# Semaphore waits at the start of the attention and feed-forward loops: some dropped, two completion counters given a starting credit

A Trainium2 kernel in raw Bass, reviewed for correctness before it was run.

## The reference

~~~python
import numpy as np
import jax
import jax.numpy as jnp
def _softmax(x, axis=-1):
    return jax.nn.softmax(x, axis=axis)
def _gelu(x):
    return jax.nn.gelu(x, approximate=True)
def _silu(x):
    return jax.nn.silu(x)
def _sigmoid(x):
    return jax.nn.sigmoid(x)
def _layernorm(x, axis=-1, eps=1e-05):
    m = jnp.mean(x, axis=axis, keepdims=True)
    v = jnp.var(x, axis=axis, keepdims=True)
    return (x - m) / jnp.sqrt(v + eps)
def _scatter_add(tgt, idx, src, axis=0):
    return tgt.at[idx].add(src)
def _segment_sum(src, seg, n):
    return jax.ops.segment_sum(src, seg, n)
kernel_name = 'mk_adaln_d1_jaxref_r2_8aa7f7'
def setup_inputs(seed: int=0):
    np.random.seed(seed)
    _w = jnp.asarray
    def _L0_attn_setup():
        import jax, jax.numpy as jnp
        import numpy as np
        B, S, E, H = (2, 1024, 1024, 16)
        D = E // H
        key = jax.random.key(seed)
        ks = jax.random.split(key, 5)
        scale = 0.02
        return {'x': jax.random.normal(ks[0], (B, S, E), dtype=jnp.float32), 'Wq': jax.random.normal(ks[1], (E, E), dtype=jnp.float32) * scale, 'Wk': jax.random.normal(ks[2], (E, E), dtype=jnp.float32) * scale, 'Wv': jax.random.normal(ks[3], (E, E), dtype=jnp.float32) * scale, 'Wo': jax.random.normal(ks[4], (E, E), dtype=jnp.float32) * scale, 'bo': jnp.zeros((E,), dtype=jnp.float32)}
    _L0_attn_in = _L0_attn_setup()
    def _L0_ffn_setup():
        import jax, jax.numpy as jnp
        import numpy as np
        K = 2
        SCALING = 16.0 / 16.0
        key = jax.random.key(seed)
        ks = jax.random.split(key, 7)
        B, T, D, O, E, R = (2, 2048, 1024, 1024, 8, 16)
        return {'x': jax.random.normal(ks[0], (B, T, D), dtype=jnp.float32), 'W': jax.random.normal(ks[1], (O, D), dtype=jnp.float32) * (1.0 / np.sqrt(D)), 'b': jax.random.normal(ks[2], (O,), dtype=jnp.float32) * 0.02, 'lora_A': jax.random.normal(ks[3], (E, R, D), dtype=jnp.float32) * (1.0 / np.sqrt(D)), 'lora_B': jax.random.normal(ks[4], (E, O, R), dtype=jnp.float32) * 0.02, 'gate_w': jax.random.normal(ks[5], (E, D), dtype=jnp.float32) * 0.02, 'gate_b': jax.random.normal(ks[6], (E,), dtype=jnp.float32) * 0.02}
    _L0_ffn_in = _L0_ffn_setup()
    _L0_c = _w((lambda *s: np.random.randn(*s).astype(np.float32) * 0.05)(4, 1024))
    _L0_wmod = _w((lambda *s: np.random.randn(*s).astype(np.float32) * 0.05)(1024, 6 * 1024) * 1024 ** (-0.5))
    _d = {'L0_attn_x': _L0_attn_in['x'], 'L0_attn_Wq': _L0_attn_in['Wq'], 'L0_attn_Wk': _L0_attn_in['Wk'], 'L0_attn_Wv': _L0_attn_in['Wv'], 'L0_attn_Wo': _L0_attn_in['Wo'], 'L0_attn_bo': _L0_attn_in['bo'], 'L0_ffn_W': _L0_ffn_in['W'], 'L0_ffn_b': _L0_ffn_in['b'], 'L0_ffn_lora_A': _L0_ffn_in['lora_A'], 'L0_ffn_lora_B': _L0_ffn_in['lora_B'], 'L0_ffn_gate_w': _L0_ffn_in['gate_w'], 'L0_ffn_gate_b': _L0_ffn_in['gate_b'], 'L0_c': _L0_c, 'L0_wmod': _L0_wmod}
    _x0 = _d['L0_attn_x']
    _d['L0_attn_x'] = jax.random.normal(jax.random.fold_in(jax.random.key(seed), 1), (4, 1024, 1024), dtype=_x0.dtype)
    del _x0
    return _d
def reference(L0_attn_x, L0_attn_Wq, L0_attn_Wk, L0_attn_Wv, L0_attn_Wo, L0_attn_bo, L0_ffn_W, L0_ffn_b, L0_ffn_lora_A, L0_ffn_lora_B, L0_ffn_gate_w, L0_ffn_gate_b, L0_c, L0_wmod):
    def _L0_attn_ref(x, Wq, Wk, Wv, Wo, bo):
        import jax, jax.numpy as jnp
        import numpy as np
        B, S, E, H = (2, 1024, 1024, 16)
        D = E // H
        b, s, e = x.shape
        def split_heads(t):
            return t.reshape(b, s, H, D).transpose(0, 2, 1, 3)
        q = split_heads(x @ Wq.T)
        k = split_heads(x @ Wk.T)
        v = split_heads(x @ Wv.T)
        scores = jnp.einsum('bhqd,bhkd->bhqk', q, k)
        causal = jnp.tril(jnp.ones((s, s), dtype=bool))
        scores = jnp.where(causal, scores, -jnp.inf)
        attn = jax.nn.softmax(scores / jnp.sqrt(jnp.float32(D)), axis=-1)
        ctx = jnp.einsum('bhqk,bhkd->bhqd', attn, v)
        ctx = ctx.transpose(0, 2, 1, 3).reshape(b, s, e)
        return ctx @ Wo.T + bo
    def _L0_ffn_ref(x, W, b, lora_A, lora_B, gate_w, gate_b):
        import jax, jax.numpy as jnp
        import numpy as np
        K = 2
        SCALING = 16.0 / 16.0
        orig_shape = x.shape
        D = orig_shape[-1]
        O = W.shape[0]
        x_flat = x.reshape(-1, D)
        base = x_flat @ W.T + b
        logits = x_flat @ gate_w.T + gate_b
        topk_logits, topk_idx = jax.lax.top_k(logits, K)
        gates = jax.nn.softmax(topk_logits, axis=-1)
        xA = jnp.einsum('nd,erd->ner', x_flat, lora_A)
        delta_all = jnp.einsum('ner,eor->neo', xA, lora_B)
        delta_topk = jnp.take_along_axis(delta_all, topk_idx[:, :, None], axis=1)
        lora_update = jnp.sum(delta_topk * gates[:, :, None], axis=1)
        out = base + SCALING * lora_update
        return out.reshape(*orig_shape[:-1], O)
    x = L0_attn_x
    mod = (_silu(L0_c) @ L0_wmod).reshape(L0_c.shape[0], 6, 1, -1)
    sa, ca, ga, sb, cb, gb = (mod[:, 0], mod[:, 1], mod[:, 2], mod[:, 3], mod[:, 4], mod[:, 5])
    ga = (2 * (ga >= 0) - 1) * jnp.maximum(jnp.abs(ga), 0.25)
    gb = (2 * (gb >= 0) - 1) * jnp.maximum(jnp.abs(gb), 0.25)
    h = _layernorm(x, axis=-1) * (1 + ca) + sa
    x = x + ga * _L0_attn_ref(h, L0_attn_Wq, L0_attn_Wk, L0_attn_Wv, L0_attn_Wo, L0_attn_bo)
    h = _layernorm(x, axis=-1) * (1 + cb) + sb
    x = x + gb * _L0_ffn_ref(h, L0_ffn_W, L0_ffn_b, L0_ffn_lora_A, L0_ffn_lora_B, L0_ffn_gate_w, L0_ffn_gate_b)
    return x
_drawn_inputs = setup_inputs
def setup_inputs(seed=0):
    import zlib
    import numpy as np
    out = dict(_drawn_inputs(seed))
    spreads = {'L0_attn_bo': (0.0, 1.046)}
    factors = {'L0_attn_Wq': 8.0,
     'L0_attn_Wk': 8.0,
     'L0_attn_Wv': 5.798,
     'L0_attn_Wo': 5.807,
     'L0_ffn_b': 37.982,
     'L0_ffn_lora_A': 4.06,
     'L0_ffn_lora_B': 4.047,
     'L0_ffn_gate_w': 4.643,
     'L0_ffn_gate_b': 43.445}
    for name, (base, spread) in spreads.items():
        noise = np.random.default_rng([zlib.crc32(name.encode()), seed]).standard_normal(out[name].shape)
        drawn = base * np.exp(spread * noise) if base else spread * noise
        out[name] = jnp.asarray(drawn.astype(out[name].dtype))
    for name, factor in factors.items():
        out[name] = (out[name] * factor).astype(out[name].dtype)
    return out
~~~

## The kernel before

This version passed the check below.

Parts that the change does not touch are left out, as marked.

~~~python
from contextlib import ExitStack
import concourse.bass as bass
from concourse import mybir
F32 = mybir.dt.float32
F32R = mybir.dt.float32r
BF16 = mybir.dt.bfloat16
I32 = mybir.dt.int32
U32 = mybir.dt.uint32
ALU = mybir.AluOpType
ACT = mybir.ActivationFunctionType
AX = mybir.AxisListType
P = 128
B, S, E = 4, 1024, 1024
H = 16
D = E // H
KT = E // P
TT = S // P
PAIRS = H // 2
NE, R = 8, 16
NAG = NE * R + NE
HALF = 512
EPS = 1e-5
QSCALE = D ** -0.5
MASKED = -3.0e38
RSQRT_MAGIC = 0x5F3759DF
NEWTON = 4
UNITS = 2 * TT
def unit_chunks(u):
    t = u % TT
    return [(k0, min(4, t + 1 - k0)) for k0 in range(0, t + 1, 4)]
CHUNK0 = [sum(len(unit_chunks(v)) for v in range(u)) for u in range(UNITS + 1)]
CHUNKS = CHUNK0[UNITS]
GROUPS = UNITS // 2
ZUNITS = 6
ZMM = KT * 3
SLOTS = UNITS + 3
ZPARTS = 3
# ... lines 38 to 54 left out
STAT_STEPS = 10 + 4 * NEWTON
def modulation_phase(nc, cT, wmod, mod_cols, identf, gate_rows):
    CH = 6 * E // HALF
    RING = 3
    with ExitStack() as ctx:
        def sb(name, shape, dt=F32):
            return ctx.enter_context(nc.sbuf_tensor(name, shape, dt))
        def sem(name):
            return ctx.enter_context(nc.semaphore(name))
# ... lines 64 to 70 left out
        psM = ctx.enter_context(nc.psum_tensor("psM", [P, 2, HALF], F32))
        psMT = ctx.enter_context(nc.psum_tensor("psMT", [P, 4, KT, B], F32))
        c_loaded = sem("c_loaded")
        w_loaded = [sem(f"w_loaded{i}") for i in range(RING)]
        exp_done, dve_chain = sem("m_exp_done"), sem("m_dve_chain")
        silu_ready, ident_zeroed, ident_ready = sem("silu_ready"), sem("ident_zeroed"), sem("ident_ready")
        row_ready, row_copied = sem("row_ready"), sem("row_copied")
# ... lines 78 to 92 left out
        @block.gpsimd
        def _(pool):
            pool.memset(identf[:, :], 0.0).then_inc(ident_zeroed, 1)
            pool.wait_ge(ident_zeroed, 1)
            pool.affine_select(out=identf[:, :], in_=identf[:, :], compare_op=ALU.not_equal, fill=1.0,
                               base=0, pattern=[[-1, P]], channel_multiplier=1).then_inc(ident_ready, 1)
        @block.scalar
        def _(act):
            act.wait_ge(c_loaded, 16)
            act.activation(c_exp[:, :, :], c_in[:, :, :], ACT.Exp, scale=-1.0).then_inc(exp_done, 1)
            for n in range(CH):
                act.wait_ge(row_ready, n + 1)
# ... lines 105 to 125 left out
        def _(dve):
            chain = [0]
            def step(ins):
                chain[0] += 1
                ins.then_inc(dve_chain, 1)
                dve.wait_ge(dve_chain, chain[0])
            dve.wait_ge(exp_done, 1)
            step(dve.tensor_scalar(c_exp[:, :, :], c_exp[:, :, :], 1.0, None, ALU.add))
            step(dve.reciprocal(c_exp[:, :, :], c_exp[:, :, :]))
# ... lines 135 to 148 left out
def attention_phase(nc, x, wqkv, mod_cols, identf, ctxT, nb=B):
    with ExitStack() as ctx:
        def sb(name, shape, dt=F32):
            return ctx.enter_context(nc.sbuf_tensor(name, shape, dt))
        def sem(name):
            return ctx.enter_context(nc.semaphore(name))
# ... lines 155 to 166 left out
        W = [sb("W_hi", [P, 3, KT, P], F32R), sb("W_lo", [P, 3, KT, P], F32R)]
        W_in = sb("W_in", [P, 2, KT, P])
        PT = [[sb(f"PT_{part}{g}", [P, 6 + 2 * g, 2 * P], F32R) for part in ("hi", "lo")] for g in range(2)]
        Pb = sb("Pb", [P, 2, S])
        Zs = sb("Zs", [P, HALF])
        ctxs = sb("ctxs", [P, S])
        ctx_lo = sb("ctx_lo", [D, 2 * P])
        hn = [Zs, sb("hn1", [P, HALF])]
        ident16, mask16 = sb("ident16", [P, P], BF16), sb("mask16", [P, P], BF16)
        one = sb("one", [P, 1])
        negmax, rowsum, rinv = sb("negmax", [P, UNITS]), sb("rowsum", [P, UNITS]), sb("rinv", [P, UNITS])
        st, dm = sb("st", [P, TT, 4, 3]), sb("dm", [P, TT, 4])
        mean, rstd, var, hvar, rtmp = [sb(n, [P, TT]) for n in ("mean", "rstd", "var", "hvar", "rtmp")]
        modb = sb("modb", [P, 2, KT])
        def psum(name, shape):
            return ctx.enter_context(nc.psum_tensor(name, shape, F32))
# ... lines 183 to 185 left out
        psZ = psum("psZ", [P, HALF])
        scores_done, max_done, exp_done, norm_done, rinv_done = (
            sem("scores_done"), sem("max_done"), sem("exp_done"), sem("norm_done"), sem("rinv_done"))
        tp_done, pthi_done, ptlo_done = sem("tp_done"), sem("pthi_done"), sem("ptlo_done")
        pv_done, ctxlo_done, ctx_done, ctx_out = sem("pv_done"), sem("ctxlo_done"), sem("ctx_done"), sem("ctx_out")
        z_done, zs_done, qkhi_done, qklo_done, qx_done = (
            sem("z_done"), sem("zs_done"), sem("qkhi_done"), sem("qklo_done"), sem("qx_done"))
# ... lines 193 to 206 left out
        def run(eng, layer_norm, step, before_last=lambda b: None):
            layer_norm(0)
            step(None, (0, 0), 1, True)
            def batch(b, last):
# ... lines 211 to 219 left out
                if not last:
                    layer_norm(b + 1)
                    step(None, (4 * b + 4, 0), 1, True)
            if nb > 1:
                with eng.Fori(0, nb - 1) as b:
                    batch(b, False)
            batch(nb - 1, True)
        block = ctx.enter_context(nc.Block())
        @block.sync
        def _(sp):
# ... lines 230 to 235 left out
            def load_x(b):
                xt = x.rearrange("b (t p) e -> b p t e", p=P)
                if not (isinstance(b, int) and b == 0):
                    sp.wait_ge(ctx_done, b * (PAIRS * GROUPS) - GROUPS)
                for half in range(2):
                    sp.dma_start(xn[:, 4 * half:4 * half + 4, :],
                                 (xt[b] if isinstance(b, int) else xt[bass.ds(b, 1)].rearrange("o p t e -> (o p) t e"))
                                 [:, 4 * half:4 * half + 4, :]).then_inc(x_in[half], 16)
            def step(att, proj, wnext, prefetch):
# ... lines 245 to 247 left out
                        load_w(nxt(proj), wnext, 0)
                    sp.wait_ge(qklo_done, val(proj, 8, 4))
                    sp.dma_start(Qx[par][0:D, :, :].bitcast(F32), Qs[par][D:P, :, :].bitcast(F32)).then_inc(qx_done, 16)
                    sp.dma_start(Qx[par][D:P, :, :].bitcast(F32), Qs[par][0:D, :, :].bitcast(F32)).then_inc(qx_done, 16)
                    if prefetch:
                        load_w(nxt(proj), wnext, 1)
                        load_w(nxt(proj), wnext, 2)
                if att is not None:
                    sp.wait_ge(ctx_done, val(att, GROUPS, GROUPS))
                    h, k = att
                    n = h * 2 + k
                    sp.dma_start((ctxT[n:n + 1] if isinstance(n, int) else ctxT[bass.ds(n, 1)])
                                 .rearrange("o p t -> (o p) t"), ctxs[:, :]).then_inc(ctx_out, 16)
            load_x(0)
            for part in range(3):
                load_w((0, 0), 0, part)
            run(sp, lambda b: None, step, before_last=load_x)
            sp.wait_ge(ctx_out, 16 * nb * PAIRS)
        @block.gpsimd
        def _(pool):
            pool.memset(ident16[:, :], 0.0).then_inc(consts_a, 1)
            pool.memset(mask16[:, :], 0.0).then_inc(consts_a, 1)
            pool.memset(one[:, :], 1.0).then_inc(consts_a, 1)
            pool.wait_ge(consts_a, 3)
            pool.affine_select(out=ident16[:, :], in_=ident16[:, :], compare_op=ALU.not_equal, fill=1.0,
                               base=0, pattern=[[-1, P]], channel_multiplier=1).then_inc(consts_ready, 1)
            pool.affine_select(out=mask16[:, :], in_=mask16[:, :], compare_op=ALU.is_ge, fill=MASKED,
                               base=0, pattern=[[-1, P]], channel_multiplier=1).then_inc(consts_ready, 1)
            def split_w(hk, part):
                n = 3 * hk[1] + part
                pool.wait_ge(w_in[n % 2], hk[0] * 48 + 16 * (n // 2 + 1))
                if not (isinstance(hk[0], int) and hk == (0, 0)):
                    pool.wait_ge(z_done, val(prev(hk), ZUNITS, 2 * part + 2))
                pool.tensor_tensor(out=W[0][:, part, :, :], in0=W_in[:, n % 2, :, :],
                                   in1=one[:, 0:1].rearrange("p (a b) -> p a b", a=1).broadcast_to([P, KT, P]),
                                   op=ALU.mult).then_inc(whi_done, 1)
                pool.wait_ge(whi_done, val(hk, 3, part + 1))
                pool.tensor_tensor(out=W[1][:, part, :, :], in0=W_in[:, n % 2, :, :],
                                   in1=W[0][:, part, :, :].bitcast(F32), op=ALU.subtract).then_inc(w_ready, 1)
            for part in range(3):
                split_w((0, 0), part)
            def step(att, proj, wnext, prefetch):
                if proj is not None and prefetch:
                    for part in range(3):
                        split_w(nxt(proj), part)
            run(pool, lambda b: None, step)
        @block.tensor
        def _(pe):
            def scores(att, u):
                par, head, t = att[1] % 2, u // TT, u % TT
                if u == 0:
                    pe.wait_ge(qklo_done, val(att, 8, 8))
                    pe.wait_ge(qx_done, val(att, 32, 32))
                pe.wait_ge(exp_done, val(att, UNITS, u - 1))
                for half in range(t // 4 + 1):
                    c0 = half * HALF
                    n = min(HALF, (t + 1) * P - c0)
                    diagonal = half == t // 4
                    out, keys = psS[u % 2][:, c0:c0 + n], Ks[par][:, head, c0:c0 + n]
                    q = slice(t * P, (t + 1) * P)
                    pe.matmul(out, Qs[par][:, head, q], keys, start=True, stop=False)
                    last = pe.matmul(out, Qx[par][:, head, q], keys, start=False, stop=not diagonal)
                    if diagonal:
                        last = pe.matmul(psS[u % 2][:, t * P:(t + 1) * P], ident16[:, :], mask16[:, :],
                                         start=False, stop=True)
                last.then_inc(scores_done, 1)
            def transposes(att, u):
                pe.wait_ge(norm_done, val(att, UNITS, u + 1))
                for n, (k0, nk) in enumerate(unit_chunks(u), CHUNK0[u]):
                    pe.wait_ge(ptlo_done, val(att, CHUNKS, n - 1))
                    for i in range(nk):
                        last = pe.transpose(psT[n % 2][:, i * P:(i + 1) * P],
                                            Pb[:, u % 2, (k0 + i) * P:(k0 + i + 1) * P], identf[:, :])
                    last.then_inc(tp_done, 1)
            def context(att, g, v_seen):
                par, head, gg = att[1] % 2, g // 4, g % 4
                pe.wait_ge(ptlo_done, val(att, CHUNKS, CHUNK0[2 * g + 2]))
                pe.wait_ge(ctx_done, val(att, GROUPS, g))
                pe.wait_ge(vlo_done, v_seen)
                hi, lo = PT[gg % 2]
                for k in range(2 * gg + 2):
                    q = slice(P if k == 2 * gg + 1 else 0, 2 * P)
                    v = Vs[par][:, head, k, :]
                    pe.matmul(psPV[:, q], v, hi[:, k, q], start=k == 0, stop=False)
                    last = pe.matmul(psPV[:, q], v, lo[:, k, q], start=False, stop=k == 2 * gg + 1)
                last.then_inc(pv_done, 1)
            def project(proj, first, unit, part):
                which, half = unit // 2, unit % 2
                if part == 0:
                    pe.wait_ge(zs_done, val(proj, ZUNITS, unit))
                    if half == 0:
                        pe.wait_ge(w_ready, val(proj, 3, which + 1))
                mms = [(k, a, b) for k in range(KT) for a, b in ((0, 0), (0, 1), (1, 0))]
                lo, hi = part * ZMM // ZPARTS, (part + 1) * ZMM // ZPARTS
                for i in range(lo, hi):
# ... lines 343 to 347 left out
            def v_transposes(proj, half, ctx_seen):
                pe.wait_ge(zs_done, val(proj, ZUNITS, 5 + half))
                pe.wait_ge(ctx_done, ctx_seen)
                pe.wait_ge(vlo_done, val(proj, 2, half))
                for i in range(4):
                    last = pe.transpose(psPV[:, i * P:(i + 1) * P], Zs[:, i * P:(i + 1) * P], identf[:, :])
                last.then_inc(vt_done, 1)
            def layer_norm(b):
                pe.wait_ge(ptlo_done, b * (PAIRS * CHUNKS))
                for half in range(2):
                    pe.wait_ge(xnorm_done, b * TT + 4 * half + 4)
# ... lines 359 to 365 left out
            def step(att, proj, wnext, prefetch):
# ... lines 367 to 369 left out
                for j in range(SLOTS):
                    if att is not None:
                        if j < UNITS:
                            scores(att, j)
                        if 2 <= j < UNITS + 2:
                            transposes(att, j - 2)
                        if j >= 4 and j % 2 == 0:
# ... lines 377 to 380 left out
                            context(att, g, seen)
                    if proj is not None:
                        if j < ZPARTS * ZUNITS:
                            project(proj, att is None, j // ZPARTS, j % ZPARTS)
                        if j in (15, 18):
                            half = (j - 15) // 3
                            v_transposes(proj, half, val(proj, GROUPS, 0) if att is None or half
                                         else val(att, GROUPS, 6))
            pe.wait_ge(consts_ready, 2)
            run(pe, layer_norm, step)
        @block.scalar
        def _(act):
            def pt_hi(att, u):
                g = u // 2
                hi = PT[g % 2][0]
                for n, (k0, nk) in enumerate(unit_chunks(u), CHUNK0[u]):
                    act.wait_ge(tp_done, val(att, CHUNKS, n + 1))
                    act.wait_ge(pv_done, val(att, GROUPS, g - 1))
                    q = (u % 2) * P
                    act.activation(hi[:, k0:k0 + nk, q:q + P],
                                   psT[n % 2][:, 0:nk * P].rearrange("p (k q) -> p k q", q=P), ACT.Copy
                                   ).then_inc(pthi_done, 1)
            def exps(att, u):
                n = (u % TT + 1) * P
                act.wait_ge(max_done, val(att, UNITS, u + 1))
                if u >= 2:
                    act.wait_ge(tp_done, val(att, CHUNKS, CHUNK0[u - 1]))
                act.activation(Pb[:, u % 2, 0:n], psS[u % 2][:, 0:n], ACT.Exp, bias=negmax[:, u:u + 1],
                               accum_out=rowsum[:, u:u + 1]).then_inc(exp_done, 1)
            def context_lo(att, g):
                act.wait_ge(pv_done, val(att, GROUPS, g + 1))
                act.wait_ge(ctx_done, val(att, GROUPS, g))
                act.activation(ctx_lo[:, :], psPV[D:P, 0:2 * P], ACT.Copy).then_inc(ctxlo_done, 1)
            def copy_z(proj, unit):
                act.wait_ge(z_done, val(proj, ZUNITS, unit + 1))
                if unit == 0:
                    act.wait_ge(vt_done, val(proj, 2, 0))
                elif unit == 5:
                    act.wait_ge(vt_done, val(proj, 2, 1))
                else:
                    act.wait_ge(qklo_done, val(proj, 8, 2 * unit))
                act.activation(Zs[:, :], psZ[:, :], ACT.Copy).then_inc(zs_done, 1)
            def qk_hi(proj, unit):
                par, c = proj[1] % 2, slice((unit % 2) * HALF, (unit % 2 + 1) * HALF)
                dst = (Qs if unit < 2 else Ks)[par]
                act.wait_ge(zs_done, val(proj, ZUNITS, unit + 1))
                for head in range(2):
                    rows = slice(head * D, (head + 1) * D)
                    act.activation(dst[rows, head, c], Zs[rows, :], ACT.Copy, scale=QSCALE if unit < 2 else 1.0
# ... lines 430 to 446 left out
            def step(att, proj, wnext, prefetch):
                for j in range(SLOTS):
                    if att is not None:
                        if 2 <= j < UNITS + 2:
                            pt_hi(att, j - 2)
                        if j < UNITS:
                            exps(att, j)
                        if j >= 4 and j % 2 == 0:
# ... lines 455 to 464 left out
        def _(dve):
            def row_max(att, u):
                dve.wait_ge(scores_done, val(att, UNITS, u + 1))
                dve.tensor_reduce(negmax[:, u:u + 1], psS[u % 2][:, 0:(u % TT + 1) * P], AX.X, ALU.max,
                                  negate=True).then_inc(max_done, 1)
            def invert(att, u):
                dve.wait_ge(exp_done, val(att, UNITS, u + 1))
                dve.reciprocal(rinv[:, u:u + 1], rowsum[:, u:u + 1]).then_inc(rinv_done, 1)
            def normalize(att, u):
                n = (u % TT + 1) * P
                dve.wait_ge(rinv_done, val(att, UNITS, u + 1))
                dve.tensor_scalar(Pb[:, u % 2, 0:n], Pb[:, u % 2, 0:n], rinv[:, u:u + 1], None, ALU.mult
                                  ).then_inc(norm_done, 1)
            def pt_lo(att, u):
                hi, lo = PT[(u // 2) % 2]
                for n, (k0, nk) in enumerate(unit_chunks(u), CHUNK0[u]):
                    dve.wait_ge(pthi_done, val(att, CHUNKS, n + 1))
                    q = (u % 2) * P
                    dve.tensor_tensor(lo[:, k0:k0 + nk, q:q + P],
                                      psT[n % 2][:, 0:nk * P].rearrange("p (k q) -> p k q", q=P),
                                      hi[:, k0:k0 + nk, q:q + P].bitcast(F32), ALU.subtract
                                      ).then_inc(ptlo_done, 1)
            def context_sum(att, g):
                head, gg = g // 4, g % 4
                dve.wait_ge(ctxlo_done, val(att, GROUPS, g + 1))
                if g == 0:
                    dve.wait_ge(ctx_out, val(att, 16, 0))
                dve.tensor_tensor(ctxs[head * D:(head + 1) * D, gg * 2 * P:(gg + 1) * 2 * P],
                                  psPV[0:D, 0:2 * P], ctx_lo[:, :], ALU.add).then_inc(ctx_done, 1)
            def qk_lo(proj, unit):
                par, c = proj[1] % 2, slice((unit % 2) * HALF, (unit % 2 + 1) * HALF)
                dst = (Qs if unit < 2 else Ks)[par]
                for head in range(2):
                    rows, other = slice(head * D, (head + 1) * D), slice((1 - head) * D, (2 - head) * D)
                    dve.wait_ge(qkhi_done, val(proj, 8, 2 * unit + head + 1))
                    if unit < 2:
                        ins = dve.scalar_tensor_tensor(out=dst[other, head, c], in0=Zs[rows, :], scalar=QSCALE,
                                                       in1=dst[rows, head, c].bitcast(F32), op0=ALU.mult,
                                                       op1=ALU.subtract)
                    else:
                        ins = dve.tensor_tensor(dst[other, head, c], Zs[rows, :], dst[rows, head, c].bitcast(F32),
                                                ALU.subtract)
                    ins.then_inc(qklo_done, 1)
            def v_lo(proj, half):
# ... lines 509 to 539 left out
            def step(att, proj, wnext, prefetch):
                for j in range(SLOTS):
                    if att is not None:
                        if 1 <= j < UNITS + 1:
                            invert(att, j - 1)
                        if j < UNITS:
                            row_max(att, j)
                        if 1 <= j < UNITS + 1:
                            normalize(att, j - 1)
                        if 2 <= j < UNITS + 2:
                            pt_lo(att, j - 2)
                        if j >= 4 and j % 2 == 0:
                            context_sum(att, (j - 4) // 2)
                    if proj is not None:
                        if j % 3 == 0 and 3 <= j <= 12:
                            qk_lo(proj, j // 3 - 1)
                        if j in (15, 18):
                            v_lo(proj, (j - 15) // 3)
            run(dve, layer_norm, step)
def feed_forward_phase(nc, x, ctxT, gate_rows, mod_cols, identf, wo, w, ag, lb, bo, bw, gate_b, out, nb=B):
    tiles = nb * TT
    with ExitStack() as ctx:
        def sb(name, shape, dt=F32):
            return ctx.enter_context(nc.sbuf_tensor(name, shape, dt))
        def sem(name):
            return ctx.enter_context(nc.semaphore(name))
        def split_pair(name, shape):
            hi = sb(name + "_hi", shape, F32R)
            at = nc.sbuf_base
            sb(name + "_bytes", shape)
            lo = nc.alloc_sbuf_tensor_at(name + "_lo", shape, F32R, offset=at)
            return hi, lo, nc.alloc_sbuf_tensor_at(name + "_in", shape, F32, offset=at)
        Wo_hi, Wo_lo, Wo_in = split_pair("Wo", [P, KT, E])
        Ww_hi, Ww_lo, Ww_in = split_pair("Ww", [P, KT, E])
        AG_hi, AG_lo, AG_in = split_pair("AG", [P, KT, NAG])
        LB_hi, LB_lo, LB_in = split_pair("LB", [P, E])
# ... lines 576 to 582 left out
        bo_b, bw_b, gate_bb = sb("bo_b", [P, E]), sb("bw_b", [P, E]), sb("gate_bb", [P, NE])
        yb = sb("yb", [P, E])
        xa = sb("xa", [P, P])
        xaT_hi, xaT_lo = sb("xaT_hi", [P, P], F32R), sb("xaT_lo", [P, P], F32R)
# ... lines 587 to 593 left out
        def psum(name, shape):
            return ctx.enter_context(nc.psum_tensor(name, shape, F32))
# ... lines 596 to 607 left out
        x1_chain, xn_done, xt_done, aff_done, h2hi_done, h2lo_done, modb_done = (
            sem("x1_chain"), sem("xn2_done"), sem("xt_done"), sem("aff_done"), sem("h2hi_done"),
            sem("h2lo_done"), sem("modb2_done"))
        ag_done, xa_copied, gap_done, e2_done, gate_chain, xa_done = (
            sem("ag_done"), sem("xa_copied"), sem("gap_done"), sem("e2_done"), sem("gate_chain"), sem("xa_done"))
        xat_done, xathi_done, xatlo_done, f_done, pf_free, yb_done, y_done = (
            sem("xat_done"), sem("xathi_done"), sem("xatlo_done"), sem("f_done"), sem("pf_free"),
            sem("yb_done"), sem("y_done"))
        block = ctx.enter_context(nc.Block())
        def val(t, per, n):
# ... lines 618 to 626 left out
        def run(eng, head, body, tail):
            head()
            def batch(b, last):
# ... lines 630 to 637 left out
                else:
                    body((m, 1), b, b + 1)
            if nb > 1:
                with eng.Fori(0, nb - 1) as b:
                    batch(b, False)
            batch(nb - 1, True)
        def new_batch(t, b, b2):
            return b2 is not b
        @block.sync
        def _(sp):
# ... lines 648 to 660 left out
                sp.dma_start(dst[:, :], src.broadcast_to([P, E])).then_inc(s, 16)
            load_ctx((0, 0), 0, 0)
            for k in range(KT):
                sp.dma_start(Wo_in[:, k, :], wo[:, k, :]).then_inc(wo_in[k], 16)
            for dst, src in ((bo_b, bo), (bw_b, bw)):
                sp.dma_start(dst[:, :], src.broadcast_to([P, E])).then_inc(rows_in, 16)
            sp.dma_start(gate_bb[:, :], gate_b.broadcast_to([P, NE])).then_inc(rows_in, 16)
            load_x((0, 0))
            load_gate(0, 0, ga, ga_in)
            load_gate(0, 1, gb, gb_in)
            for i in range(2):
                sp.dma_start(Ww_in[:, 4 * i:4 * i + 4, :], w[:, 4 * i:4 * i + 4, :]).then_inc(ww_in[i], 16)
            sp.dma_start(AG_in[:, :, :], ag).then_inc(aglb_in, 16)
            sp.dma_start(LB_in[:, :], lb).then_inc(aglb_in, 16)
            load_ctx((0, 1), 0, 1)
            load_x((0, 1))
            def store(t):
                sp.wait_ge(y_done, val(t, 1, 1))
                n = number(t)
                dst = of[n] if isinstance(n, int) else of[bass.ds(n, 1)].rearrange("o p e -> (o p) e")
                sp.dma_start(dst, xt[:, t[1] % 2, :]).then_inc(out_done[t[1] % 2], 16)
            def body(t, b, b2, ahead=None):
                b3, tile = ahead
                if b3 is not None:
                    sp.wait_ge(clo_done, val(t, 1, 1))
                    load_ctx(add(t, 2), b3, tile)
                if ahead_gate(t, b, b2, ahead):
                    sp.wait_ge(x1_done, val(t, 1, 1))
                    load_gate(b + 1, 0, ga, ga_in)
                store(t)
                if new_batch(t, b, b2):
                    sp.wait_ge(yb_done, val(t, 1, 1))
                    load_gate(b2, 1, gb, gb_in)
                if b3 is not None:
                    sp.wait_ge(out_done[t[1] % 2], uses(t))
# ... lines 696 to 698 left out
            def batch(b, last):
# ... lines 700 to 707 left out
                else:
                    body((m, 1), b, b + 1, (b + 1, 1))
            if nb > 1:
                with sp.Fori(0, nb - 1) as b:
                    batch(b, False)
            batch(nb - 1, True)
            for par in range(2):
                sp.wait_ge(out_done[par], 16 * (tiles // 2))
        @block.gpsimd
        def _(pool):
            pool.iota(iota_i[:, :], pattern=[[1, NE]], base=0, channel_multiplier=0).then_inc(iota_done, 1)
            def context_lo(t):
                pool.wait_ge(chi_done, val(t, 1, 1))
                pool.tensor_tensor(out=c_lo[:, :, :], in0=ctx_in[:, t[1] % 2, :, :],
                                   in1=c_hi[:, :, :].bitcast(F32), op=ALU.subtract).then_inc(clo_done, 1)
            def residual(t):
                pool.wait_ge(yb_done, val(t, 1, 1))
                pool.tensor_tensor(out=xt[:, t[1] % 2, :], in0=xt[:, t[1] % 2, :], in1=yb[:, :], op=ALU.add
                                   ).then_inc(y_done, 1)
            def head():
                context_lo((0, 0))
                context_lo((0, 1))
            def body(t, b, b2):
                if not (isinstance(t[0], int) and number(t) + 2 >= tiles):
                    context_lo(add(t, 2))
                residual(t)
            run(pool, head, body, lambda t, b: residual(t))
        @block.tensor
        def _(pe):
            def output_projection(t, begin=False):
                pe.wait_ge(clo_done, val(t, 1, 1))
                pe.wait_ge(po_free, val(t, 1, 0))
                for k in range(KT):
                    if begin:
                        pe.wait_ge(wo_ready, k + 1)
                    for a, wv in ((c_hi, Wo_hi), (c_hi, Wo_lo), (c_lo, Wo_hi)):
                        for half in range(2):
                            c = slice(half * HALF, (half + 1) * HALF)
                            last = pe.matmul(psO[:, c], a[:, k, :], wv[:, k, c], start=k == 0 and wv is Wo_hi and a is c_hi,
                                             stop=k == KT - 1 and a is c_lo)
                last.then_inc(o_done, 1)
            def norm_transposes(t):
                pe.wait_ge(xn_done, val(t, 1, 1))
                pe.wait_ge(aff_done, val(t, 2, 0))
                for k in range(KT):
                    last = pe.transpose(psH[:, k // 4, k % 4, :], xn2[:, k * P:(k + 1) * P], identf[:, :])
                    if k % 4 == 3:
                        last.then_inc(xt_done, 1)
            def feed_forward(t, begin=False):
                pe.wait_ge(h2lo_done, val(t, 1, 1))
                pe.wait_ge(pf_free, val(t, 1, 0))
                pe.wait_ge(xa_copied, val(t, 1, 0))
                if begin:
                    pe.wait_ge(ww_ready, KT + 2)
                def base(k, half, stop=False):
                    c = slice(half * HALF, (half + 1) * HALF)
                    pe.matmul(psF[:, c], h2_hi[:, k, :], Ww_hi[:, k, c], start=k == 0, stop=False)
                    pe.matmul(psF[:, c], h2_hi[:, k, :], Ww_lo[:, k, c], start=False, stop=False)
                    pe.matmul(psF[:, c], h2_lo[:, k, :], Ww_hi[:, k, c], start=False, stop=False)
                for k in range(KT):
                    base(k, 0)
                    pe.matmul(psA[:, 0:NAG], h2_hi[:, k, :], AG_hi[:, k, :], start=k == 0, stop=False)
                    pe.matmul(psA[:, 0:NAG], h2_hi[:, k, :], AG_lo[:, k, :], start=False, stop=False)
                    last = pe.matmul(psA[:, 0:NAG], h2_lo[:, k, :], AG_hi[:, k, :], start=False, stop=k == KT - 1)
                last.then_inc(ag_done, 1)
                for k in range(KT):
                    if k == 5:
                        pe.wait_ge(xa_done, val(t, 1, 1))
                        pe.wait_ge(xatlo_done, val(t, 1, 0))
                        pe.transpose(psX[:, 0:P], xa[:, :], identf[:, :]).then_inc(xat_done, 1)
                    base(k, 1)
                pe.wait_ge(xatlo_done, val(t, 1, 1))
                for half in range(2):
                    c = slice(half * HALF, (half + 1) * HALF)
                    pe.matmul(psF[:, c], xaT_hi[:, :], LB_hi[:, c], start=False, stop=False)
                    pe.matmul(psF[:, c], xaT_hi[:, :], LB_lo[:, c], start=False, stop=False)
                    last = pe.matmul(psF[:, c], xaT_lo[:, :], LB_hi[:, c], start=False, stop=True)
                last.then_inc(f_done, 1)
            def head():
                output_projection((0, 0), begin=True)
                norm_transposes((0, 0))
            def body(t, b, b2):
                output_projection(add(t, 1))
                feed_forward(t)
                norm_transposes(add(t, 1))
            pe_head = head
# ... lines 794 to 846 left out
        def _(dve):
            X_STEPS = 3 + STAT_STEPS
            G_STEPS = 10
# ... lines 850 to 881 left out
            def gating(t):
# ... lines 883 to 888 left out
                chain(dve.tensor_tensor(logits[:, :], psA[:, P:NAG], gate_bb[:, :], ALU.add))
                dve.tensor_copy(xa[:, :], psA[:, 0:P]).then_inc(xa_copied, 1)
                chain(dve.max(out=top[:, :], in_=logits[:, :]))
                dve.tensor_tensor(gap[:, :], top[:, 1:2], top[:, 0:1], ALU.subtract).then_inc(gap_done, 1)
# ... lines 893 to 896 left out
                chain(dve.reciprocal(g1[:, :], g2[:, :]))
                chain(dve.tensor_tensor(g2[:, :], e2[:, :], g1[:, :], ALU.mult))
                chain(dve.tensor_scalar(first[:, :], iota[:, :], topf[:, 0:1], g1[:, :], ALU.is_equal, ALU.mult))
                chain(dve.tensor_scalar(gates[:, :], iota[:, :], topf[:, 1:2], g2[:, :], ALU.is_equal, ALU.mult))
                chain(dve.tensor_tensor(gates[:, :], gates[:, :], first[:, :], ALU.add))
                assert count[0] == G_STEPS
                dve.wait_ge(xa_copied, val(t, 1, 1))
                dve.tensor_tensor(xa[:, :].rearrange("p (e r) -> p e r", r=R),
                                  xa[:, :].rearrange("p (e r) -> p e r", r=R),
                                  gates[:, :].rearrange("p (e o) -> p e o", o=1).broadcast_to([P, NE, R]),
                                  ALU.mult).then_inc(xa_done, 1)
            def xa_lo(t):
                dve.wait_ge(xathi_done, val(t, 1, 1))
                dve.tensor_tensor(xaT_lo[:, :], psX[:, 0:P], xaT_hi[:, :].bitcast(F32), ALU.subtract
                                  ).then_inc(xatlo_done, 1)
            def output(t, b, starts):
                dve.wait_ge(f_done, val(t, 1, 1))
                dve.wait_ge(y_done, val(t, 1, 0))
                dve.tensor_tensor(yb[:, :], psF[:, :], bw_b[:, :], ALU.add).then_inc(pf_free, 1)
                if starts:
                    dve.wait_ge(gb_in, b * 16 + 16)
                dve.wait_ge(pf_free, val(t, 1, 1))
                dve.tensor_tensor(yb[:, :], yb[:, :], gb[:, :], ALU.mult).then_inc(yb_done, 1)
            def norm_lo(t):
                dve.wait_ge(h2hi_done, val(t, 1, 1))
                dve.tensor_tensor(h2_lo[:, :, :], h2n[:, :, :], h2_hi[:, :, :].bitcast(F32), ALU.subtract
                                  ).then_inc(h2lo_done, 1)
            def head():
                for k in range(KT):
                    dve.wait_ge(wo_hi, k + 1)
                    dve.tensor_tensor(Wo_lo[:, k, :], Wo_in[:, k, :], Wo_hi[:, k, :].bitcast(F32), ALU.subtract
                                      ).then_inc(wo_ready, 1)
                for k in range(KT):
                    dve.wait_ge(ww_hi, k + 1)
                    dve.tensor_tensor(Ww_lo[:, k, :], Ww_in[:, k, :], Ww_hi[:, k, :].bitcast(F32), ALU.subtract
# ... lines 932 to 956 left out
def program(nc, x, cT, wmod, wqkv, wo, w, ag, lb, bo, bw, gate_b, out, nb=B):
    gate_rows = nc.dram_tensor("gate_rows", [B, 2, E], F32, kind="Internal").ap()
    ctxT = nc.dram_tensor("ctxT", [nb * PAIRS, P, S], F32, kind="Internal").ap()
    with ExitStack() as ctx:
        identf = ctx.enter_context(nc.sbuf_tensor("identf", [P, P], F32))
        mod_cols = ctx.enter_context(nc.sbuf_tensor("mod_cols", [P, 4, KT, B], F32))
        modulation_phase(nc, cT, wmod, mod_cols, identf, gate_rows)
        attention_phase(nc, x, wqkv, mod_cols, identf, ctxT, nb)
        feed_forward_phase(nc, x, ctxT, gate_rows, mod_cols, identf, wo, w, ag, lb, bo, bw, gate_b, out, nb)
def kernel(L0_attn_x, L0_attn_Wq, L0_attn_Wk, L0_attn_Wv, L0_attn_Wo, L0_attn_bo, L0_ffn_W, L0_ffn_b,
           L0_ffn_lora_A, L0_ffn_lora_B, L0_ffn_gate_w, L0_ffn_gate_b, L0_c, L0_wmod):
# ... lines 968 to 972 left out
    def by_pair(a):
        return a.T.reshape(KT, P, PAIRS, P).transpose(2, 1, 0, 3)
    c, W, A, gw = (np.asarray(a) for a in (L0_c, L0_ffn_W, L0_ffn_lora_A, L0_ffn_gate_w))
    arrays = {
# ... lines 977 to 989 left out
    args = [nc.dram_tensor(f"in_{n}", a.shape, F32, kind="ExternalInput").ap() for n, a in arrays.items()]
    out = nc.dram_tensor("out", (B, S, E), F32, kind="ExternalOutput").ap()
# ... lines 992 to 995 left out
~~~

## The change

The change removes waits whose target is zero or negative on the first trip of the batch loop, where the loop variable is held in a register. Where an earlier wait already implies the order, the wait is guarded by the unit, chunk or group index, or deleted. Where nothing else implies it, for the `ctxs` and `yb` buffers, the counter is primed by a memset of the buffer. The targets on `ctx_out` and `y_done` then move up by that one credit.

~~~diff
--- before.py
+++ after.py
@@ -261,9 +261,9 @@
             load_x(0)
             for part in range(3):
                 load_w((0, 0), 0, part)
             run(sp, lambda b: None, step, before_last=load_x)
-            sp.wait_ge(ctx_out, 16 * nb * PAIRS)
+            sp.wait_ge(ctx_out, 16 * (nb * PAIRS + 1))
         @block.gpsimd
         def _(pool):
             pool.memset(ident16[:, :], 0.0).then_inc(consts_a, 1)
             pool.memset(mask16[:, :], 0.0).then_inc(consts_a, 1)
@@ -297,9 +297,10 @@
                 par, head, t = att[1] % 2, u // TT, u % TT
                 if u == 0:
                     pe.wait_ge(qklo_done, val(att, 8, 8))
                     pe.wait_ge(qx_done, val(att, 32, 32))
-                pe.wait_ge(exp_done, val(att, UNITS, u - 1))
+                if u >= 2:
+                    pe.wait_ge(exp_done, val(att, UNITS, u - 1))
                 for half in range(t // 4 + 1):
                     c0 = half * HALF
                     n = min(HALF, (t + 1) * P - c0)
                     diagonal = half == t // 4
@@ -313,17 +314,19 @@
                 last.then_inc(scores_done, 1)
             def transposes(att, u):
                 pe.wait_ge(norm_done, val(att, UNITS, u + 1))
                 for n, (k0, nk) in enumerate(unit_chunks(u), CHUNK0[u]):
-                    pe.wait_ge(ptlo_done, val(att, CHUNKS, n - 1))
+                    if n >= 2:
+                        pe.wait_ge(ptlo_done, val(att, CHUNKS, n - 1))
                     for i in range(nk):
                         last = pe.transpose(psT[n % 2][:, i * P:(i + 1) * P],
                                             Pb[:, u % 2, (k0 + i) * P:(k0 + i + 1) * P], identf[:, :])
                     last.then_inc(tp_done, 1)
             def context(att, g, v_seen):
                 par, head, gg = att[1] % 2, g // 4, g % 4
                 pe.wait_ge(ptlo_done, val(att, CHUNKS, CHUNK0[2 * g + 2]))
-                pe.wait_ge(ctx_done, val(att, GROUPS, g))
+                if g:
+                    pe.wait_ge(ctx_done, val(att, GROUPS, g))
                 pe.wait_ge(vlo_done, v_seen)
                 hi, lo = PT[gg % 2]
                 for k in range(2 * gg + 2):
                     q = slice(P if k == 2 * gg + 1 else 0, 2 * P)
@@ -394,9 +397,10 @@
                 g = u // 2
                 hi = PT[g % 2][0]
                 for n, (k0, nk) in enumerate(unit_chunks(u), CHUNK0[u]):
                     act.wait_ge(tp_done, val(att, CHUNKS, n + 1))
-                    act.wait_ge(pv_done, val(att, GROUPS, g - 1))
+                    if g >= 2:
+                        act.wait_ge(pv_done, val(att, GROUPS, g - 1))
                     q = (u % 2) * P
                     act.activation(hi[:, k0:k0 + nk, q:q + P],
                                    psT[n % 2][:, 0:nk * P].rearrange("p (k q) -> p k q", q=P), ACT.Copy
                                    ).then_inc(pthi_done, 1)
@@ -408,9 +412,10 @@
                 act.activation(Pb[:, u % 2, 0:n], psS[u % 2][:, 0:n], ACT.Exp, bias=negmax[:, u:u + 1],
                                accum_out=rowsum[:, u:u + 1]).then_inc(exp_done, 1)
             def context_lo(att, g):
                 act.wait_ge(pv_done, val(att, GROUPS, g + 1))
-                act.wait_ge(ctx_done, val(att, GROUPS, g))
+                if g:
+                    act.wait_ge(ctx_done, val(att, GROUPS, g))
                 act.activation(ctx_lo[:, :], psPV[D:P, 0:2 * P], ACT.Copy).then_inc(ctxlo_done, 1)
             def copy_z(proj, unit):
                 act.wait_ge(z_done, val(proj, ZUNITS, unit + 1))
                 if unit == 0:
@@ -487,9 +492,9 @@
             def context_sum(att, g):
                 head, gg = g // 4, g % 4
                 dve.wait_ge(ctxlo_done, val(att, GROUPS, g + 1))
                 if g == 0:
-                    dve.wait_ge(ctx_out, val(att, 16, 0))
+                    dve.wait_ge(ctx_out, val(att, 16, 16))
                 dve.tensor_tensor(ctxs[head * D:(head + 1) * D, gg * 2 * P:(gg + 1) * 2 * P],
                                   psPV[0:D, 0:2 * P], ctx_lo[:, :], ALU.add).then_inc(ctx_done, 1)
             def qk_lo(proj, unit):
                 par, c = proj[1] % 2, slice((unit % 2) * HALF, (unit % 2 + 1) * HALF)
@@ -554,8 +559,9 @@
                         if j % 3 == 0 and 3 <= j <= 12:
                             qk_lo(proj, j // 3 - 1)
                         if j in (15, 18):
                             v_lo(proj, (j - 15) // 3)
+            dve.memset(ctxs[:, :], 0.0).then_inc(ctx_out, 16)
             run(dve, layer_norm, step)
 def feed_forward_phase(nc, x, ctxT, gate_rows, mod_cols, identf, wo, w, ag, lb, bo, bw, gate_b, out, nb=B):
     tiles = nb * TT
     with ExitStack() as ctx:
@@ -674,9 +680,9 @@
             sp.dma_start(LB_in[:, :], lb).then_inc(aglb_in, 16)
             load_ctx((0, 1), 0, 1)
             load_x((0, 1))
             def store(t):
-                sp.wait_ge(y_done, val(t, 1, 1))
+                sp.wait_ge(y_done, val(t, 1, 2))
                 n = number(t)
                 dst = of[n] if isinstance(n, int) else of[bass.ds(n, 1)].rearrange("o p e -> (o p) e")
                 sp.dma_start(dst, xt[:, t[1] % 2, :]).then_inc(out_done[t[1] % 2], 16)
             def body(t, b, b2, ahead=None):
@@ -730,8 +736,9 @@
             def body(t, b, b2):
                 if not (isinstance(t[0], int) and number(t) + 2 >= tiles):
                     context_lo(add(t, 2))
                 residual(t)
+            pool.memset(yb[:, :], 0.0).then_inc(y_done, 1)
             run(pool, head, body, lambda t, b: residual(t))
         @block.tensor
         def _(pe):
             def output_projection(t, begin=False):
@@ -754,10 +761,8 @@
                     if k % 4 == 3:
                         last.then_inc(xt_done, 1)
             def feed_forward(t, begin=False):
                 pe.wait_ge(h2lo_done, val(t, 1, 1))
-                pe.wait_ge(pf_free, val(t, 1, 0))
-                pe.wait_ge(xa_copied, val(t, 1, 0))
                 if begin:
                     pe.wait_ge(ww_ready, KT + 2)
                 def base(k, half, stop=False):
                     c = slice(half * HALF, (half + 1) * HALF)
@@ -772,9 +777,8 @@
                 last.then_inc(ag_done, 1)
                 for k in range(KT):
                     if k == 5:
                         pe.wait_ge(xa_done, val(t, 1, 1))
-                        pe.wait_ge(xatlo_done, val(t, 1, 0))
                         pe.transpose(psX[:, 0:P], xa[:, :], identf[:, :]).then_inc(xat_done, 1)
                     base(k, 1)
                 pe.wait_ge(xatlo_done, val(t, 1, 1))
                 for half in range(2):
@@ -910,9 +914,9 @@
                 dve.tensor_tensor(xaT_lo[:, :], psX[:, 0:P], xaT_hi[:, :].bitcast(F32), ALU.subtract
                                   ).then_inc(xatlo_done, 1)
             def output(t, b, starts):
                 dve.wait_ge(f_done, val(t, 1, 1))
-                dve.wait_ge(y_done, val(t, 1, 0))
+                dve.wait_ge(y_done, val(t, 1, 1))
                 dve.tensor_tensor(yb[:, :], psF[:, :], bw_b[:, :], ALU.add).then_inc(pf_free, 1)
                 if starts:
                     dve.wait_ge(gb_in, b * 16 + 16)
                 dve.wait_ge(pf_free, val(t, 1, 1))
~~~

## The check

The check is the build for the chip, then a run in the instruction-level simulator with its race detector on. The run must end, and the outputs must be finite and agree with the reference within bounds. The ways it can end:

A. it passes
B. a data race: two accesses to the same memory (SBUF, PSUM or DRAM) that nothing orders, a PSUM bank conflict among them
C. a semaphore race: a wait that different increments can meet, or an increment or clear that is not ordered with a wait and can change what the wait sees
D. deadlock or hang: instructions wait on each other for ever, whether the build finds the cycle, the simulator stops, or the run times out
E. NaN or inf turns up in an output or on the way
F. wrong values: finite, but they differ from the reference by more than the check allows
G. a read of memory that was never written or still holds another tile's data, or an access out of bounds
H. the build refuses the kernel: no space, an operand or instruction that the hardware rules do not allow, or a check of the builder such as low-precision accumulation
I. the chip stops the program with an error

## The review, before the run

**`psF` without `pf_free` (least trust).** `feed_forward(t)` now writes `psF` after only `h2lo_done`, with no direct wait for `output(t-1)` to have read it.
- On DVE, `output` issues its `psF` read with `.then_inc(pf_free, 1)` and then runs `dve.wait_ge(pf_free, val(t, 1, 1))`. Any later DVE instruction therefore follows the read.
- The order holds if `norm_lo(t)` comes after `output(t-1)` in the DVE body, which is not shown.
- `norm_lo(t)` needs transposes that PE issues after all of `feed_forward(t-1)`, while from PE `output(t-1)` needs only `f_done`. Output first is the natural order, and the functions are defined in that order.
- If `norm_lo` came first, this would be a race on two PSUM banks.

**`psA` without `xa_copied`.** At k == 5 of the previous tile PE waited on `xa_done`. DVE raises that after `dve.wait_ge(xa_copied, val(t, 1, 1))`, and the logits read was chained earlier. Closed.

**`psX` without the k == 5 `xatlo_done` wait.** The previous tile already waited `xatlo_done` for `val(t, 1, 1)`, which equals the removed target. Closed.

**`psS`, u = 0 and 1.** The last readers are units 14 and 15 of the previous pair.
- In slot 17 PE waits `norm_done` for 16 units.
- `normalize` waits `rinv_done`, and the reciprocal waited on `exp_done`, which itself follows `max_done`. Closed.

**`psT`, n = 0 and 1.** `CHUNKS` is 24. `context(att, 7)` waits `ptlo_done` for `CHUNK0[16]` = 24 of its pair, before the next step. The old targets were both 24·idx, already met. They never covered the layer-norm use, so nothing is lost there.

**`psPV` at g = 0.**
- With a projection in the previous step, `v_transposes(proj, 1, ...)` in slot 18 waits `ctx_done` for 8·(idx+1).
- At a batch boundary the `att is None` step waits `val(proj, GROUPS, 0)`.
- Both are the removed value, and `vlo_done` still guards the V data.

**`ctx_lo` at g = 0.** ACT waits `pv_done` for context 0 of this pair. PE issued that context after the `ctx_done` wait above, so the previous DVE read is ordered transitively.

**`PT` at g = 0 and 1.** ACT's own `context_lo(att, 7)` waited `pv_done` for all eight groups of the previous pair. That is at least both removed targets.

**`ctx_out` counts.**
- The DVE memset gives 16 and each pair's store gives 16.
- Pair i waits 16·i+16, which is the memset plus stores 0 to i−1.
- Store i needs `ctx_done` from pair i, which follows that wait, so no later increment can stand in.
- The final target is 16·33 = 528, the total for nb = 4.

**Doubt on legality.** A compute instruction adds 16 to a counter that a DMA also uses. The Trainium skill's DMA page advises a dedicated semaphore that is 0 at first DMA use, and its overview says compute semaphores step by 1. Here the counter is 16 before the first store. Every increment is ordered, so this matters here only if the advice is enforced or the chip needs it. No visible line does the same thing with a compute instruction.

**`y_done` counts.**
- The Pool memset gives 1 and `residual(n)` makes the total n+2.
- `output(n)` waits n+1, so residual n−1 has finished with `yb`. `store(n)` waits n+2.
- Both visible waiters moved together, and all increments come from Pool in order.

**New memsets.** `ctxs` is cleared on DVE before `run`, and the first `context_sum` waits for 16. `yb` is cleared on Pool, and the first DVE write in `output` waits for 1. An undisclosed earlier scratch use of `yb` would race, but `y_done` has no other visible waiter.

**Deadlock and numerics.** Both credits are issued before any wait that consumes them, and removed waits cannot create a cycle. No arithmetic, shape or dtype changed, and both zeroed buffers are overwritten before use.

The edits follow a consistent rule. The targets dropped or primed reach zero or below on the first trip, while `po_free` and `aff_done` are called with `add(t, 1)` inside the loop and stay.

Chances: A 70%, B 11%, C 6%, D 2%, E 0.5%, F 1%, G 1%, H 8%, I 0.5%.

Forecast: A

## The result

The version passed the check.

## Which parts matter

Each of these was run through the same check:

- the change without its part at lines 265 to 301 (from `sp.wait_ge(ctx_out, 16 * nb * PAIRS)`) of the kernel before: read memory that it had not written, or went out of bounds ("RuntimeError: Attempt to read data for sbuf tensor ctxs (id: 36) accessed memory that's potentially conflicting with /   - yb (line 568, ")
- the change without its part at lines 317 to 325 (from `pe.wait_ge(ptlo_done, val(att, CHUNKS, n - 1))`) of the kernel before: passed the check
- the change without its part at lines 758 to 914 (from `pe.wait_ge(pf_free, val(t, 1, 0))`) of the kernel before: failed with a data race ("RaceCondition: Single-core race (core 0) / WRITE(yb) without proper synchronization with prior op READ(yb) which is Pool instruction #270, but this WRITE is only synchronized with Pool instructions through #269. / Prior Instruction I-10776 :  PL TensorTensor wait:S[yb_done]>=31 out=[dt.float32@xt_set:[[2048, 128], [1, 1024]]] in=[dt.float32@xt_set:[[2048, 128], [1, 1024]], dt.float32@yb_set:[[1024, 128], [1, 1024]]] op=AluOpType.add  update:S[y_done]++1")

## Why

The change holds because both starting credits are matched by every visible wait on their counter, and because nearly all of the dropped waits can be shown from the printed lines to be implied by others. The exception is `psF`.

**`ctx_out`, the end of the attention phase.** The DVE line `dve.memset(ctxs[:, :], 0.0).then_inc(ctx_out, 16)` adds 16. With nb = 4 and PAIRS = 8 there are 32 stores of 16, so the total is 512 + 16 = 528. The line `sp.wait_ge(ctx_out, 16 * (nb * PAIRS + 1))` asks for exactly 528.

The old target of 512 is met by the memset and 31 stores, so the last store need not have finished. The run without this part stopped with "Attempt to read data for sbuf tensor ctxs (id: 36) accessed memory that's potentially conflicting with" and then "yb". The late read of `ctxs` falls in bytes that the next phase gives to `yb`. That part also holds the `scores` guard, but taking the guard out only restores a wait that the earlier, passing version had.

**`ctx_out`, between pairs.** Pair i waits for 16·i + 16, which is the memset plus stores 0 to i−1. Store i follows `ctx_done` of pair i, so only one store is in flight and no later increment can fill the count. With the old target, store i−1 could still be reading `ctxs` while `context_sum` writes it (not run).

**`y_done` and `yb`.** The Pool memset gives 1, and `residual(n)` brings the count to n + 2. `output(n)` waits n + 1, so `residual(n-1)` has read `yb`.

The run without lines 758 to 914 puts back `dve.wait_ge(y_done, val(t, 1, 0))` and fails on "WRITE(yb)" against a Pool read with "wait:S[yb_done]>=31". Taking `val(t, 1, 1)` as number + 1, that read is `residual` of tile 30. `output` of tile 31 then waits for 31, which is the memset plus residuals 0 to 29, one short. The counts give the same shortfall on earlier tiles; whether some other wait orders those, and so why this one is reported, is not shown.

`store` moved to n + 2 as well. At n + 1 it could send `xt` before its residual is added (not run).

**Dropped waits in `feed_forward`.**
- `psX`: the previous tile's `pe.wait_ge(xatlo_done, val(t, 1, 1))` equals the removed target.
- `psA`: PE waited `xa_done` in the previous tile, and DVE raises that only after `dve.wait_ge(xa_copied, val(t, 1, 1))`, with the logits read chained earlier.
- `psF`: `h2lo_done` covers it if DVE runs `output(t-1)` before `norm_lo(t)`. That body is left out; the passing run with the race detector is the evidence.

**Guards in attention.** With 24 chunks per pair, `context(att, 7)` already waits for all 24 `ptlo_done`, so chunks 0 and 1 need nothing. The run that puts back the waits of lines 317 to 325 also passed, so the check passes with those waits or without them.

**Not settled.** The `scores`, `pt_hi` and `context_lo` guards were not run on their own. The run of lines 758 to 914 mixes the `yb` count with the three deleted waits and fails on `yb`, so it says nothing for or against those deletions.

## On a chip

The memset raises `ctx_out` to 16 by a compute instruction before the first store uses that counter, while the page "DMA: Bandwidth & Descriptors" of the Trainium skill says that a DMA's semaphore is to be dedicated and must be 0 at its first DMA use. The simulator accepted this; nothing shown tells what a chip does with it.

## The review in hindsight

The forecast was right. The deciding step was counting each credit against all its visible waits: "The final target is 16·33 = 528, the total for nb = 4" and "`output(n)` waits n+1, so residual n−1 has finished with `yb`". The two failing runs break at exactly these two counts.

The least trust went to `psF`, whose order depends on a DVE body that is left out. That was a fair place for doubt, and no run isolates it.

One gap is real. The review treated 528 as a matter of matching totals and did not ask what the final wait protects. Its only worry about the new `yb` memset was an earlier scratch use of `yb` itself. The run shows that `ctxs` of the attention phase and `yb` of the feed-forward phase share bytes. The final `ctx_out` wait is therefore what keeps the last store apart from the next phase. Both tensors are scoped to their phase by an `ExitStack`, which made reuse of the space worth considering.

The 8% for a refusal over the 16-step compute increment did not come about; the build accepted it.

## What to carry to other kernels

When a counter is given a starting credit, list every wait on it, the final drain of the phase included, and raise each by that credit; one wait left behind is met one event early. Before putting such a credit on a counter that a DMA raises, as `ctx_out` is here, weigh the rule named under On a chip, which it does not keep. Ask of a phase's last wait which tensors of the next phase take over the same bytes. Before a wait is dropped, look for the earlier wait on the same engine that implies its target, and write both targets out as numbers. If a run with a part left out fails on one line, it need not tell anything about the other lines of that part.
